# A change to a kernel

A Trainium2 kernel in raw Bass. Each change is traced through the code before it is run; then its result is given, and at the end why.

## The inputs

From the reference program:

~~~python
kernel_name = 'mk_decoder_postln_d1_seqx_r4_331bc4'
~~~

The reference program's inputs, by name, type and shape:

~~~text
x: float32 [16, 112, 1024]
ctx_4096: float32 [16, 375, 1024]
L0_attn_Wqkv: float32 [1024, 768]
L0_attn_bqkv: float32 [768]
L0_attn_Wo: float32 [256, 1024]
L0_attn_bo: float32 [1024]
L0_xattn_Wq: float32 [1024, 1024]
L0_xattn_bq: float32 [1024]
L0_xattn_Wk: float32 [1024, 1024]
L0_xattn_bk: float32 [1024]
L0_ffn_gate_qweight: int32 [128, 2752]
L0_ffn_gate_scales: float32 [8, 2752]
L0_ffn_gate_qzeros: int32 [8, 344]
L0_ffn_gate_g_idx: int32 [1024]
L0_ffn_up_qweight: int32 [128, 2752]
L0_ffn_up_scales: float32 [8, 2752]
L0_ffn_up_qzeros: int32 [8, 344]
L0_ffn_up_g_idx: int32 [1024]
L0_ffn_down_qweight: int32 [344, 1024]
L0_ffn_down_scales: float32 [21, 1024]
L0_ffn_down_qzeros: int32 [21, 128]
L0_ffn_down_g_idx: int32 [2752]
~~~

## The kernel

This version passes the check below. Parts that the changes do not touch are left out, as marked.

~~~python
from contextlib import ExitStack
import numpy as np
import concourse.bass as bass
from concourse import mybir
F32 = mybir.dt.float32
F16 = mybir.dt.float16
BF16 = mybir.dt.bfloat16
I32 = mybir.dt.int32
U32 = mybir.dt.uint32
ALU = mybir.AluOpType
ACT = mybir.ActivationFunctionType
AX = mybir.AxisListType
RMAX = bass.bass_isa.ReduceOp.max
P = 128
EPS = 1e-5
PASSES = ((0, 0), (0, 1), (1, 0))
def decoder_layer(nc, t_in, out):
    x_d, ctx_d = t_in["x"], t_in["ctx_4096"]
    NB, S, D = x_d.shape
    CTX = ctx_d.shape[1]
    HD = t_in["L0_attn_Wo"].shape[0]
    FF = t_in["L0_ffn_gate_qweight"].shape[1]
    GU = t_in["L0_ffn_gate_scales"].shape[0]
    GD = t_in["L0_ffn_down_scales"].shape[0]
    KC = D // P
    HC = HD // P
    GB = 4
    NG = NB // GB
    TG = GB * S
    NT = NB * S
    NI = -(-FF // P)
    FP = NI * P
    LASTC = FF - (NI - 1) * P
    TT = NT // P
    HALF = 512
    CP = [min(P, CTX - c * P) for c in range(-(-CTX // P))]
    CC = len(CP)
    XS = 1024.0
    XF = 256.0
    NP = 4
    NF = NT // 2
    OPS = 7
# ... lines 43 to 49 left out
    h_d = nc.dram_tensor("h_scratch", (TT, P, NI, 2, P), F16).ap()
    tabr_d = nc.dram_tensor("table_scratch", (2, 4 * GU, FF), BF16).ap()
# ... lines 52 to 54 left out
    with ExitStack() as ctx:
        def sem(name):
            return ctx.enter_context(nc.semaphore(name))
        def sb(name, shape, dt):
            return ctx.enter_context(nc.sbuf_tensor(name, shape, dt))
        ARENA = 203 * 1024
        arena = sb("arena", [P, ARENA // 4], F32)
        def carve(byte, shape, dt):
            size = {F32: 4, I32: 4, U32: 4, F16: 2, BF16: 2}[dt]
            n = int(np.prod(shape)) * size
            assert byte % 4 == 0 and n % 4 == 0 and byte + n <= ARENA, (byte, n)
            v = arena[:, byte // 4:(byte + n) // 4]
            if dt is not F32:
                v = v.bitcast(dt)
            if len(shape) == 2:
                v = v.rearrange("p (a b) -> p a b", b=shape[1])
            elif len(shape) == 3:
                v = v.rearrange("p (a b c) -> p a b c", b=shape[1], c=shape[2])
            elif len(shape) == 4:
                v = v.rearrange("p (a b c d) -> p a b c d", b=shape[1], c=shape[2], d=shape[3])
            return v
# ... lines 76 to 79 left out
        at_xt = at_xs + 2 * D * 4
        at_yo = at_xt + KC * TG * 4
# ... lines 82 to 85 left out
        CTXP = CC * P
        at_pt3 = at_ctxt + KC * CTXP * 4
        at_ub = at_pt3 + CC * S * 4
        x2t = carve(at_x2t, [2, KC, NT], F16)
        wk = carve(at_x2t, [KC, D], F32)
        wq = [carve(at_x2t + KC * D * 4 + i * KC * P * 4, [KC, P], F32) for i in range(2)]
        sel = [carve(at_tab + m * 4 * P, [2, P], BF16) for m in range(2)]
        tabc = [carve(at_tab + 8 * P + s * 8 * P, [2, 2 * P], BF16) for s in range(2)]
# ... lines 94 to 152 left out
        assert at_xb + 2 * sum(NX) + 2 + 2 * FP <= at_tab
# ... lines 154 to 156 left out
        wgu = [None, None]
        wgu[0] = carve(at_f, [4 * OPS, 2, P], F16)
        at_f += OPS * 8 * P * 2
        wf32 = carve(at_f, [OPS * HALF], F32)
# ... lines 161 to 166 stand in the diff
        at_f += NT * 4
        wgu[1] = carve(at_f, [4 * OPS, 2, P], F16)
        at_spare = at_f + 8 * D
        at_f += OPS * 8 * P * 2
        wds = [carve(at_f + i * 4 * D, [2, D], F16) for i in range(2)]
        at_f += 8 * D
        h_f = carve(at_f, [TG], F32)
        g_a = [carve(at_f + (1 + i) * TG * 4, [TG], F32) for i in range(2)]
        g_b, g_c, g_d = [carve(at_f + (3 + i) * TG * 4, [TG], F32) for i in range(3)]
        g_act = g_a[0]
        up_c = wf32[:, D:D + TG]
# ... lines 178 to 183 left out
        NWT = 14
# ... lines 185 to 187 left out
        WD_GROUPS = ((0, 4), (4, 7), (7, 11), (11, NWT), (NWT, NWT + 3), (NWT + 3, NI - 2))
        def wd_in(lo, hi):
            if lo >= NWT:
                return wdb[:, lo - NWT:hi - NWT]
            k, first = lo // (NWT // 2), lo // (NWT // 2) * (NWT // 2)
# ... lines 193 to 211 left out
        inv_g, sc_u, inv_d, ghu = col("inv_g"), col("sc_u"), col("inv_d"), col("ghu")
        rowid, nib, four = col("rowid", 1), col("nib", 1), col("masks", KC)
# ... lines 214 to 226 left out
        psum = ctx.enter_context(nc.psum_tensor("psum", [P, 8 * 512], F32))
        bk = [psum[:, i * 512:(i + 1) * 512] for i in range(8)]
# ... lines 229 to 275 left out
        s_y3 = sem("sum3_ready"); s_hi = sem("x2_hi_ready"); s_lo = sem("x2_lo_ready")
        s_x2t = sem("x2T_in"); s_x2f = sem("x2_f32_permuted")
        s_qw = [sem(f"qw_in{i}") for i in range(2)]; s_tc = [sem(f"tabc_in{i}") for i in range(2)]
        s_qd = sem("qw_down_in")
        s_ga = sem("gather_in_psum"); s_wf = sem("weights_f32_ready"); s_dq = sem("dequant_step")
        s_z = sem("no_low_part"); s_wh = sem("weights_hi_ready"); s_wl = sem("weights_lo_ready")
        s_uo = sem("last_up_copied"); s_gp = sem("gate_in_psum"); s_up = sem("up_in_psum")
        s_si = sem("silu_ready"); s_hf = sem("h_f32_ready"); s_hh = sem("h_hi_ready"); s_hl = sem("h_lo_ready")
        s_ho = [sem(f"h_out{i}") for i in range(2)]
# ... lines 285 to 297 left out
        s_wds, WS0 = s_xs[2:4], 16 * NG
# ... lines 299 to 310 left out
        def is_last(i):
            return isinstance(i, int) and i == NI - 1
        def chunk_in(n, c):
            return (32 if c == CC - 1 else 16) * (n + 1)
        def known(n, limit):
            return isinstance(n, int) and n < limit
        def batches(g, has):
            for b in range(GB):
                n = g * GB + b
# ... lines 320 to 325 stand in the diff
        def pair(i, k):
            return [2 * i + k] if i < NP and k < 2 else []
        MIXED_ORDER = (2, 0, 3, 1)
        def half_of(p, i):
            t = MIXED_ORDER[p] if mixed(i) else p
            return t, t // 2, p < 2 if mixed(i) else p % 2 == 0
        T = {}
        @block.vector
        def _(dve):
            for i in range(2):
                dve.sem_inc(s_yout[i], 16)
                dve.sem_inc(s_x1o[i], 16)
                dve.sem_inc(s_ho[i], 32)
                dve.sem_inc(s_fin[i], 16)
            dve.sem_inc(s_hf, 2)
            dve.sem_inc(s_hl, 1)
            dve.sem_inc(s_hh, 1)
# ... lines 343 to 605 left out
            def context_max(n, c):
                dve.wait_ge(s_cx[c], chunk_in(n, c))
                ins = dve.tensor_reduce(cmx[0:CP[c], c:c + 1], cx[0:CP[c], c, :], AX.X, ALU.max,
# ... lines 609 to 616 left out
            def context_factor(n, b, undo=True):
                k = [1]
                def step(ins):
                    ins.then_inc(s_cf, 1)
# ... lines 621 to 629 left out
            def context_lo(n, b, c):
                dve.wait_ge(s_ch, CC * n + c + 1)
                dve.scalar_tensor_tensor(cxp[b % 2][0:CP[c], c, 1, :], cx[0:CP[c], c, :], fc[0:CP[c], b:b + 1],
                                         cxp[b % 2][0:CP[c], c, 0, :], ALU.mult, ALU.subtract).then_inc(s_cl, 1)
            def probs_lo(n):
                dve.wait_ge(s_ph, n + 1)
                for c in range(CC):
# ... lines 637 to 642 stand in the diff
                dve.reciprocal(rc3[0:S, b:b + 1], rs3[0:S, b:b + 1]).then_inc(s_rc3, 1)
# ... lines 644 to 648 left out
                if not known(n, 2):
                    dve.wait_ge(s_lo, n - 1)
                for h in range(2):
                    cols = slice(h * HALF, (h + 1) * HALF)
                    dve.wait_ge(s_at, 2 * n + h + 1)
                    dve.scalar_tensor_tensor(y[:, cols], bk[6 + h][0:S, :], rc3[0:S, b:b + 1],
                                             xr3[0:S, b % 2, cols], ALU.mult, ALU.add).then_inc(s_y3, 1)
# ... lines 656 to 661 left out
            def cross_attention(g, more):
                for b, n, has in batches(g, more):
# ... lines 664 to 668 left out
                    if has(1) and not known(n, 1):
# ... lines 670 to 674 left out
                    probs_lo(n)
# ... lines 676 to 682 stand in the diff
            k = [0]
            def factor_step(ins):
                ins.then_inc(s_fs, 1)
                k[0] += 1
                dve.wait_ge(s_fs, k[0])
            def largest_of_m(lo, hi, to):
                dve.wait_ge(s_me, 2 + hi)
                factor_step(dve.tensor_reduce(mgp[:, to:to + 1], m32[:, lo:hi, :].rearrange("p a b -> p (a b)"), AX.X,
# ... lines 691 to 723 left out
            for c in reversed(range(KC)):
                dve.wait_ge(s_mh, KC - c)
                dve.scalar_tensor_tensor(mp[:, c, 1, :], m32[:, c, :], fm, mp[:, c, 0, :], ALU.mult,
                                         ALU.subtract).then_inc(s_ml, 1)
            dve.wait_ge(s_ub, 1)
            dve.tensor_copy(u_b[0:S, :], psum[0:S, 2048:3072]).then_inc(s_ube, 1)
# ... lines 730 to 734 left out
            cross_attention(0, True)
# ... lines 736 to 772 stand in the diff
                count = CM0 + 3 * (j - NP)
                dve.wait_ge(s_wf, q)
                dve.wait_ge(s_cmb, count + 1)
                dve.tensor_tensor(s1, u1, u2, ALU.add).then_inc(s_cmb, 1)
                dve.tensor_tensor(u1, g1, u1, ALU.subtract)
                dve.wait_ge(s_cmb, count + 2)
# ... lines 779 to 806 stand in the diff
                    dve.scalar_tensor_tensor(xabp[i][0:S, 1, :], tsum[i][0:S, :], XF, xabp[i][0:S, 0, :],
# ... lines 808 to 814 stand in the diff
                for p in pair(i, 0):
                    sum_lo(p)
                hidden(i, 1)
                if more:
                    scaled(q + 1, 1, s_cmb if mixed(i + 1) else None)
                    masked(down_no(i), 2, s, i)
# ... lines 821 to 858 left out
            def mixed_chunk(i, s, e):
# ... lines 860 to 882 left out
                dequant(down_no(i), 2, s, i)
# ... lines 884 to 886 left out
                hidden_f32(i, 2, g_d, g_c)
                hidden_lo(i, 2)
                up_first(v, 1, bank)
# ... lines 890 to 897 stand in the diff
            with dve.Fori(NP // 2, NI // 2 - 1) as e:
# ... lines 899 to 902 left out
            with dve.Fori(0, TT // 2) as e:
                for s in range(2):
# ... lines 905 to 907 left out
                    for c in range(2):
                        cols = slice(c * HALF, (c + 1) * HALF)
# ... lines 910 to 915 left out
        def _(pool):
# ... lines 917 to 963 left out
            def m_chunk(e, i):
# ... lines 965 to 968 left out
                for k, w in enumerate((D // 2, D // 4, D // 8)):
                    pool.wait_ge(s_uc, 4 * m + k + 1)
                    to = part[:, 0:w] if w > P else acc_u[:, bass.ds(m * P, P)]
                    pool.tensor_tensor(to, part[:, 0:w], part[:, w:2 * w], ALU.add).then_inc(s_uc, 1)
                pool.wait_ge(s_uc, 4 * m + 4)
                pool.tensor_tensor(part, wk[:, bass.ds(m, 1), :].rearrange("p o d -> p (o d)"),
                                   bqc[:, bass.ds(m, 1)].to_broadcast([P, D]), ALU.mult).then_inc(s_pu, 1)
# ... lines 976 to 982 left out
            def g_lo(k, y, q):
                t = slice(q * 2 * S, (q + 1) * 2 * S)
                pool.wait_ge(s_ge, k + 1)
                pool.tensor_tensor(gtp[:, 1, y, t], g_f, gtp[:, 0, y, t], ALU.subtract).then_inc(s_gl, 1)
# ... lines 987 to 992 stand in the diff
                        inverse_std(NB + n - 1, S)
# ... lines 994 to 1003 stand in the diff
                g_lo(y, y, 0)
# ... lines 1005 to 1008 left out
            def low_part_of_last(q):
                pool.wait_ge(s_wl, q)
                pool.memset(wds[1][LASTC:P, 1, :], 0.0).then_inc(s_z, 1)
                pool.wait_ge(s_z, 1)
# ... lines 1013 to 1034 stand in the diff
                (one1, one2), (two1, two2) = [
                    [x[0:S, :].rearrange("p (q c) -> p q c", c=KC)[:, :, h * KC // 2:(h + 1) * KC // 2] for h in range(2)]
                    for x in xab]
                three, one, minus_four, two = [tsum[k][0:S, h * HALF:(h + 1) * HALF].rearrange("p (c q) -> p q c", q=P)
# ... lines 1039 to 1041 left out
                pool.tensor_tensor(three, two2, two1, ALU.subtract).then_inc(s_tb, 1)
                pool.tensor_tensor(one, two1, one1, ALU.subtract).then_inc(s_tb, 1)
# ... lines 1044 to 1046 left out
                pool.tensor_tensor(minus_four, one2, two, ALU.subtract).then_inc(s_tb, 1)
# ... lines 1048 to 1077 left out
        def _(act):
# ... lines 1079 to 1134 left out
            def g_out(k, y, q):
                act.wait_ge(s_g, k + 1)
                act.activation(gtp[:, 0, y, q * 2 * S:(q + 1) * 2 * S], bk[2 + y % 2][:, 0:2 * S], ACT.Identity,
                               scale=kg, bias=v2s[:, y:y + 1])
# ... lines 1139 to 1142 left out
            def context_hi(n, b, c):
                if c == 0:
                    act.wait_ge(s_cf, 4 * n + 4)
                act.activation(cxp[b % 2][0:CP[c], c, 0, :], cx[0:CP[c], c, :], ACT.Identity,
                               scale=fc[0:CP[c], b:b + 1]).then_inc(s_ch, 1)
            def x2_hi(n, b):
# ... lines 1149 to 1151 left out
                act.activation(x2f[0:S, :].rearrange("p (c q) -> p c q", c=KC),
                               yo[0:S, b % 2, :].rearrange("p (q c) -> p c q", c=KC), ACT.Identity,
                               scale=XF).then_inc(s_x2f, 1)
                if not known(n, 1):
                    act.wait_ge(s_x2t, 16 * n)
                act.wait_ge(s_x2f, n + 1)
                act.activation(x2p[0:S, 0, :], x2f[0:S, :], ACT.Identity).then_inc(s_hi, 1)
            def probs_hi(n):
                act.wait_ge(s_pt3, n + 1)
# ... lines 1161 to 1166 stand in the diff
                    act.activation(sp_[0:S, 0:CTX], sp_[0:S, 0:CTX], ACT.Exp, bias=nm3[0:S, :],
                                   accum_out=rs3[0:S, b:b + 1]).then_inc(s_ex3, 1)
                    if has(2):
                        g_out(KC + 4 * n + 1, 4 * (b % 2) + 1, 1 - b // 2)
                    probs_hi(n)
                    if has(2):
# ... lines 1173 to 1178 stand in the diff
                        for c in range(CC):
                            context_hi(n + 2, (b + 2) % GB, c)
# ... lines 1181 to 1193 left out
            act.activation(c0[0:S, :], bk[6][0:S, KC:KC + 1], ACT.Identity).then_inc(s_v2e, 1)
            act.wait_ge(s_fs, T["fm"])
            act.wait_ge(s_me, KC + 2)
            for c in reversed(range(KC)):
                if c < KC - 2:
                    act.wait_ge(s_ml, KC - 2 - c)
                act.activation(mp[:, c, 0, :], m32[:, c, :], ACT.Identity, scale=fm).then_inc(s_mh, 1)
            act.wait_ge(s_fs, T["g"])
            act.wait_ge(s_tabo, 16 * 12)
            act.wait_ge(s_selo, 16)
            for y in range(KC):
                g_out(y, y, 0)
                if y == 0:
                    act.wait_ge(s_t, T["sel"])
                if y < CC:
                    context_hi(1, 1, y)
            g_out(KC, 0, 1)
            cross_attention(0, True)
# ... lines 1212 to 1246 stand in the diff
                    if p:
                        act.wait_ge(s_tt[i], TT0 + 16 * p)
                    act.activation(xabp[i][0:S, 0, :], tsum[i][0:S, :], ACT.Identity, scale=XF).then_inc(s_th, 1)
            def high_sums(q, s):
                act.wait_ge(s_wf, q + 1)
                high_of_operands(s, 4, OPS)
# ... lines 1253 to 1259 stand in the diff
                    sum_hi(p)
                hidden(i, 1)
                if more and not mixed(i + 1):
                    high_part(q + 1, 1 - s, 1)
# ... lines 1264 to 1267 left out
                hidden(i, 2)
# ... lines 1269 to 1279 left out
            def mixed_chunk(i, s, e):
# ... lines 1281 to 1290 left out
                hidden_hi(i, 1)
# ... lines 1292 to 1295 left out
                high_part(down_no(i), s, 2, e)
                act.wait_ge(s_ad, AD0 + 7 * v + 5)
                silu(2, g_c)
                act.wait_ge(s_ad, AD0 + 7 * v + 6)
# ... lines 1300 to 1307 stand in the diff
            with act.Fori(NP // 2, NI // 2 - 1) as e:
                for s in range(2):
# ... lines 1310 to 1313 left out
        def _(pe):
            def transposed_rows(g, places):
                for k in places:
# ... lines 1317 to 1321 left out
                    for b in range(GB):
                        mm = pe.transpose(bk[xt_bank[k % 4]][:, b * S:(b + 1) * S], xs[0:S, b, KC - 1 - k::KC],
                                          ident[0:S, 0:S])
                    mm.then_inc(s_xt, 1)
            def product(out, pairs, last=None):
                for k, (a, r) in enumerate(pairs):
                    mm = pe.matmul(out, a, r, start=(k == 0), stop=(k == len(pairs) - 1))
                return mm
            pe.wait_ge(s_const, 4)
            def self_attention(g, more):
                pe.wait_ge(s_xl, KC * (g + 1))
                if known(g, 1):
                    for c in reversed(range(KC)):
                        pe.wait_ge(s_wpl, KC - c)
                        for f in range(2):
                            for w, a in PASSES:
                                mm = pe.matmul(bk[2 + f][:, 0:TG], wqp[:, c, w, f * P:(f + 1) * P], xtp[:, a, c, :],
# ... lines 1339 to 1429 left out
            for h in range(2):
                mm = pe.matmul(psum[0:S, 2048 + h * HALF:2048 + (h + 1) * HALF], ones[:].to_broadcast([P, S]),
# ... lines 1432 to 1440 left out
            def logits(n, b):
# ... lines 1442 to 1444 left out
                product(bk[5][0:S, 0:CTX], [(gtp[:, w, c, b * S:(b + 1) * S], cxt[b % 2][:, a, c, 0:CTX])
                                            for c in range(KC) for w, a in PASSES]).then_inc(s_l, 1)
            def probs_t(n):
# ... lines 1448 to 1450 left out
                for r in range(CC):
                    mm = pe.transpose(bk[4][0:CP[r], r * P:r * P + S], sp_[0:S, r * P:r * P + CP[r]],
                                      ident[0:S, 0:S])
                mm.then_inc(s_pt3, 1)
            def attended(n, b):
                pe.wait_ge(s_pl, n + 1)
                if known(n, 1):
                    pe.wait_ge(s_v2e, 1)
                    pe.wait_ge(s_cf, 4 + 1)
                else:
                    pe.wait_ge(s_y3, 2 * n)
# ... lines 1462 to 1477 stand in the diff
                    g_chunk(KC + 4 * n + 4)
            pe.wait_ge(s_me, KC + 2)
            pe.wait_ge(s_x1t[0], 32)
            for c in reversed(range(KC)):
                pe.wait_ge(s_ml, KC - c)
                for y in range(2):
                    for w, a in PASSES:
                        mm = pe.matmul(bk[2 + y][:, 0:2 * S], mp[:, c, w, y * P:(y + 1) * P], x1t[:, a, c, 0:2 * S],
                                       start=(c == KC - 1 and (w, a) == PASSES[0]),
                                       stop=(c == 0 and (w, a) == PASSES[-1]))
                    if c == 0:
                        mm.then_inc(s_g, 1)
            for k in range(2, KC + 1):
                g_chunk(k)
# ... lines 1492 to 1516 stand in the diff
            def gather_down(q, i):
                pe.wait_ge(s_sc, 16 * (i + 1))
                free_banks(q)
                for h in range(2):
                    for k, base in enumerate((2048, 3072)):
                        rows_ = slice(64 * k, 64 * k + 64)
                        mm = pe.matmul(psum[:, base + h * HALF:base + (h + 1) * HALF], selc[rows_, :],
# ... lines 1524 to 1542 stand in the diff
                        gather_gu(3 * i + 3, 1, 1 - s, e + s)
                    if t == (3 if joint else 2):
                        gather_down(down_no(i), i)
            WEIGHTS = dict(G1=0, G2=1, S3=2, U2=3, S1=4, S2=5, S4=6)
            def rows_operand(name, a, c, b):
                cols = slice(b * TG, (b + 1) * TG)
# ... lines 1549 to 1553 left out
            def seventh(out, s, weights, rows_, b):
                at = 4 * WEIGHTS[weights]
                product(out, [(wgu[s][:, at + c, w, :], rows_operand(rows_, a, c, b))
                              for c in range(KC // 2) for w, a in PASSES]).then_inc(s_pr, 1)
            def mixed_chunk(i, s, e):
                last = known(i, NI) and i == NI - 2
                for b in range(2):
# ... lines 1561 to 1569 left out
                    if b == 0:
# ... lines 1571 to 1574 left out
                        pe.wait_ge(s_wl, 3 * i + 1)
# ... lines 1576 to 1583 left out
                    if b == 0 and not last:
                        gather_gu(3 * i + 3, 1, 1 - s, e + s)
                    pe.wait_ge(s_cp, CP0 + v + 1)
                    seventh(bank[0], s, "S4", "X22", b)
                    pe.wait_ge(s_ad, AD0 + 7 * v + 1)
# ... lines 1589 to 1600 stand in the diff
            for i in range(2):
                pe.wait_ge(s_tt[i], TT0 + 4 * NB)
            with pe.Fori(NP // 2, NI // 2 - 1) as e:
# ... lines 1604 to 1611 left out
            def down_chunk(s, i, c):
                passes = PASSES if i < NI - 1 else ((0, 0), (1, 0))
                for w, a in passes:
                    mm = pe.matmul(bk[2 * s + c], ht[s][:, i, a, :], weights_of(i, w, c),
                                   start=(i == 0 and (w, a) == PASSES[0]), stop=(i == NI - 1 and (w, a) == passes[-1]))
                return mm
            def first_tile():
                pe.wait_ge(s_hf, 4 * NI + 1)
                for i in range(NI):
# ... lines 1621 to 1626 left out
                    for c in range(2):
                        if i == 0 and c == 1:
                            pe.wait_ge(s_hf, 4 * NI + 2)
                        mm = down_chunk(0, i, c)
# ... lines 1631 to 1649 left out
        def _(sp):
# ... lines 1651 to 1777 left out
            def load_x2t(n):
# ... lines 1779 to 1786 stand in the diff
                        if has(2):
                            load_ctx(n + 2, c)
                        if c == 0 and not known(n, 1):
                            store_x2(n - 1, (b + 1) % 2)
                    if has(1):
                        if not known(n, 1):
# ... lines 1793 to 1796 left out
                        for c in range(CC):
# ... lines 1798 to 1804 stand in the diff
                    if has(2):
                        sp.wait_ge(s_y3, 2 * (n + 1))
# ... lines 1807 to 1822 stand in the diff
            cross_attention(NG - 1, False)
            def load_down(i, w):
                rows8 = t_in["L0_ffn_down_qweight"][bass.ds(i * (P // 8), w // 8), :]
                for at in range(0, P, w):
                    sp.dma_start(wbuf_d.bitcast(I32)[at:at + w, :], rows8.unsqueeze(1).to_broadcast([w // 8, 8, D])
                                 ).then_inc(s_qd, 16)
                sp.dma_start(selc, seld_d[bass.ds(i, 1)].rearrange("o q c -> q (o c)")).then_inc(s_sc, 16)
            def load_first_tile():
                sp.wait_ge(s_ho[0], 32 * NI)
                sp.dma_start(ht[0][:, 0:NI - 1], h_d[0, :, 0:NI - 1]).then_inc(s_h0, 16)
            def store_wd(i, s):
                sp.dma_start(wd_d[bass.ds(i, 1)].rearrange("o p x -> p (o x)"),
                             wds[s].rearrange("p l d -> p (l d)")).then_inc(s_wds[s], 16)
            def load_wd(k):
                lo, hi = WD_GROUPS[k]
                sp.dma_start(wd_in(lo, hi).rearrange("p i l d -> p i (l d)"),
                             wd_d[lo:hi].rearrange("i p x -> p i x")).then_inc(s_wdl[k], 16)
# ... lines 1840 to 1852 left out
            def store_h(i, u):
                half = slice(u * TT // 2, (u + 1) * TT // 2)
                for l in range(2):
                    of = h_st[:, l, u * NT // 2:(u + 1) * NT // 2].rearrange("p (t c) -> p t c", c=P)
                    to = h_d[half, :, bass.ds(i, 1), l, :].rearrange("t p o c -> p t (o c)")
# ... lines 1858 to 1966 left out
    arrays, t_in = {}, {}
# ... lines 1968 to 1970 left out
        t_in[name] = nc.dram_tensor(f"in_{name}", a.shape, _mybir.dt.from_np(a.dtype), kind="ExternalInput").ap()
# ... lines 1972 to 1975 left out
~~~

## The check

Each version is built for the chip and then run in the instruction-level simulator with its race detector on. The run must end, and the outputs must be finite and agree with the reference within bounds. A version can fail by a data race, a semaphore race, a deadlock, NaN or inf, wrong values, a read of memory that it has not written, or a refusal by the build. The simulator fills memory that was never written with NaN and refuses most reads of bytes that still belong to an earlier tile.

## Change 1, to the kernel above

~~~diff
--- before.py
+++ after.py
@@ -161,6 +161,8 @@
         at_f += OPS * HALF * 4
         qw = [[carve(at_f + (s * 2 + m) * 4 * P, [P], U32) for m in range(2)] for s in range(2)]
         at_f += 16 * P
+        qw_first = [carve(at_xt + KC * CTXP * 4 + m * 4 * P, [P], U32) for m in range(2)]
+        assert at_xt + KC * CTXP * 4 + 8 * P <= at_yo
         wbuf_d = carve(at_f, [D], F32)
         at_f += 4 * D
         h_st = carve(at_f, [2, NT], F16)
@@ -320,6 +322,8 @@
                 yield b, n, (lambda k, b=b: has or b + k < GB)
         def mixed(i):
             return not isinstance(i, int) or NP <= i < NI - 1
+        def strips_of(q):
+            return psum[:, 0:2048] if known(q, 2) else psum[:, 2048:4096]
         def mixed_banks(s, b):
             return [bk[(2 * s + 3 * b + k) % 4][:, 0:TG] for k in range(4)]
         NPAIR = NB // 2
@@ -637,6 +641,60 @@
                     ins = dve.scalar_tensor_tensor(pt3[0:CP[c], 1, c, :], bk[4][0:CP[c], c * P:c * P + S], XS,
                                                    pt3[0:CP[c], 0, c, :], ALU.mult, ALU.subtract)
                 ins.then_inc(s_pl, 1)
+            def masked(q, kind, s, e):
+                if kind < 2:
+                    w = wf32[:, kind * D:(kind + 1) * D]
+                    dve.wait_ge(s_qw[s], 32 * (e + 1))
+                    if not isinstance(q, int) or q >= 2:
+                        dve.wait_ge(s_wh, q - 1)
+                        dve.wait_ge(s_wl, q - 1)
+                    words = qw_first if known(q, 2) else qw[s]
+                    dve.tensor_tensor(w.bitcast(U32).rearrange("p (j n) -> p j n", j=8),
+                                      words[kind].unsqueeze(1).to_broadcast([P, 8, P]),
+                                      four.bitcast(U32).unsqueeze(2).to_broadcast([P, 8, P]),
+                                      ALU.bitwise_and).then_inc(s_dq, 1)
+                else:
+                    w = wbuf_d
+                    dve.wait_ge(s_qd, 16 * (NI + 1) if is_last(e) else 16 * (e + 1))
+                    dve.tensor_scalar(w.bitcast(U32), w.bitcast(U32), nib.bitcast(U32), 15,
+                                      ALU.logical_shift_right, ALU.bitwise_and).then_inc(s_dq, 1)
+            def scaled(q, kind, done=None):
+                w = wbuf_d if kind == 2 else wf32[:, kind * D:(kind + 1) * D]
+                scales, zeros = psum[:, 2048:3072], psum[:, 3072:4096]
+                if kind < 2:
+                    w = w.rearrange("p (k r c) -> p r k c", k=2, r=4)
+                    strips = strips_of(q).rearrange("p (r k h c) -> p r k h c", r=4, k=2, h=2)
+                    scales, zeros = strips[:, :, :, 0, :], strips[:, :, :, 1, :]
+                dve.wait_ge(s_ga, q + 1)
+                dve.wait_ge(s_dq, 2 * q + 1)
+                dve.tensor_tensor(w, w.bitcast(U32), zeros, ALU.subtract).then_inc(s_dq, 1)
+                dve.wait_ge(s_dq, 2 * q + 2)
+                dve.tensor_tensor(w, w, scales, ALU.mult).then_inc(s_wf if done is None else done, 1)
+            def dequant(q, kind, s, e):
+                masked(q, kind, s, e)
+                scaled(q, kind)
+            def hidden_f32(i, p, up, gate):
+                n = LASTC if is_last(i) else P
+                dve.wait_ge(s_si, 4 * i + p + 1)
+                dve.wait_ge(s_hh, 4 * i + p + 1)
+                dve.wait_ge(s_hl, 4 * i + p + 1)
+                dve.scalar_tensor_tensor(h_f[0:n, :], up[0:n, :], sc_u[0:n, :], gate[0:n, :], ALU.mult,
+                                         ALU.mult).then_inc(s_hf, 1)
+            def hidden_lo(i, p):
+                n = LASTC if is_last(i) else P
+                t, u, first = half_of(p, i)
+                if first:
+                    dve.wait_ge(s_ho[u], 32 * (i + 1))
+                dve.wait_ge(s_hh, 4 * i + p + 2)
+                cols = slice(t * TG, (t + 1) * TG)
+                dve.tensor_tensor(h_st[0:n, 1, cols], h_f[0:n, :], h_st[0:n, 0, cols], ALU.subtract).then_inc(s_hl, 1)
+            def hidden(i, t):
+                if is_last(i):
+                    dve.wait_ge(s_uo, t + 1)
+                else:
+                    dve.wait_ge(s_up, 4 * i + t + 1)
+                hidden_f32(i, t, up_c if is_last(i) else bk[2 + t % 2][:, 0:TG], g_act)
+                hidden_lo(i, t)
             def add_attended(n, b):
                 y = yo[0:S, b % 2, :]
                 dve.wait_ge(s_ex3, n + 1)
@@ -676,7 +734,13 @@
                     if has(2):
                         context_max(n + 2, 1)
                         context_max(n + 2, 2)
+                    if known(n, NB) and n == NB - 2:
+                        dequant(0, 0, 0, 0)
+                    if known(n, NB) and n == NB - 1:
+                        hidden(0, 0)
                     add_attended(n, b)
+                    if known(n, NB) and n == NB - 2:
+                        dequant(1, 1, 0, 0)
                     if has(2):
                         context_largest(n + 2)
                         context_factor(n + 2, (b + 2) % GB)
@@ -736,37 +800,6 @@
             with dve.Fori(1, NG - 1) as g:
                 cross_attention(g, True)
             cross_attention(NG - 1, False)
-            def masked(q, kind, s, e):
-                if kind < 2:
-                    w = wf32[:, kind * D:(kind + 1) * D]
-                    dve.wait_ge(s_qw[s], 32 * (e + 1))
-                    if not isinstance(q, int) or q >= 2:
-                        dve.wait_ge(s_wh, q - 1)
-                        dve.wait_ge(s_wl, q - 1)
-                    dve.tensor_tensor(w.bitcast(U32).rearrange("p (j n) -> p j n", j=8),
-                                      qw[s][kind].unsqueeze(1).to_broadcast([P, 8, P]),
-                                      four.bitcast(U32).unsqueeze(2).to_broadcast([P, 8, P]),
-                                      ALU.bitwise_and).then_inc(s_dq, 1)
-                else:
-                    w = wbuf_d
-                    dve.wait_ge(s_qd, 16 * (NI + 1) if is_last(e) else 16 * (e + 1))
-                    dve.tensor_scalar(w.bitcast(U32), w.bitcast(U32), nib.bitcast(U32), 15,
-                                      ALU.logical_shift_right, ALU.bitwise_and).then_inc(s_dq, 1)
-            def scaled(q, kind, done=None):
-                w = wbuf_d if kind == 2 else wf32[:, kind * D:(kind + 1) * D]
-                scales, zeros = psum[:, 2048:3072], psum[:, 3072:4096]
-                if kind < 2:
-                    w = w.rearrange("p (k r c) -> p r k c", k=2, r=4)
-                    strips = psum[:, 2048:4096].rearrange("p (r k h c) -> p r k h c", r=4, k=2, h=2)
-                    scales, zeros = strips[:, :, :, 0, :], strips[:, :, :, 1, :]
-                dve.wait_ge(s_ga, q + 1)
-                dve.wait_ge(s_dq, 2 * q + 1)
-                dve.tensor_tensor(w, w.bitcast(U32), zeros, ALU.subtract).then_inc(s_dq, 1)
-                dve.wait_ge(s_dq, 2 * q + 2)
-                dve.tensor_tensor(w, w, scales, ALU.mult).then_inc(s_wf if done is None else done, 1)
-            def dequant(q, kind, s, e):
-                masked(q, kind, s, e)
-                scaled(q, kind)
             def weight_sums(q, j):
                 part = [wf32[:, k * HALF:(k + 1) * HALF] for k in range(OPS)]
                 g1, g2, u1, u2, s1, s2, s4 = part
@@ -779,28 +812,6 @@
                 dve.tensor_tensor(s2, s1, g1, ALU.subtract).then_inc(s_cmb, 1)
                 dve.wait_ge(s_cmb, count + 3)
                 dve.tensor_tensor(s4, g2, s2, ALU.subtract).then_inc(s_wf, 1)
-            def hidden_f32(i, p, up, gate):
-                n = LASTC if is_last(i) else P
-                dve.wait_ge(s_si, 4 * i + p + 1)
-                dve.wait_ge(s_hh, 4 * i + p + 1)
-                dve.wait_ge(s_hl, 4 * i + p + 1)
-                dve.scalar_tensor_tensor(h_f[0:n, :], up[0:n, :], sc_u[0:n, :], gate[0:n, :], ALU.mult,
-                                         ALU.mult).then_inc(s_hf, 1)
-            def hidden_lo(i, p):
-                n = LASTC if is_last(i) else P
-                t, u, first = half_of(p, i)
-                if first:
-                    dve.wait_ge(s_ho[u], 32 * (i + 1))
-                dve.wait_ge(s_hh, 4 * i + p + 2)
-                cols = slice(t * TG, (t + 1) * TG)
-                dve.tensor_tensor(h_st[0:n, 1, cols], h_f[0:n, :], h_st[0:n, 0, cols], ALU.subtract).then_inc(s_hl, 1)
-            def hidden(i, t):
-                if is_last(i):
-                    dve.wait_ge(s_uo, t + 1)
-                else:
-                    dve.wait_ge(s_up, 4 * i + t + 1)
-                hidden_f32(i, t, up_c if is_last(i) else bk[2 + t % 2][:, 0:TG], g_act)
-                hidden_lo(i, t)
             def sum_lo(p):
                 for i in (1, 0):
                     dve.wait_ge(s_th, TH0 + 2 * p + 2 - i)
@@ -808,7 +819,8 @@
                                              ALU.mult, ALU.subtract).then_inc(s_tl, 1)
             def chunk(i, s, e, more):
                 q = 3 * i + 2
-                hidden(i, 0)
+                if not known(i, 1):
+                    hidden(i, 0)
                 if more:
                     dequant(q, 0, 1 - s, e + s)
                     masked(q + 1, 1, 1 - s, e + s)
@@ -890,8 +902,6 @@
                 summed(v, 7)
                 hidden_f32(i, 3, g_b, g_a[1])
                 hidden_lo(i, 3)
-            dequant(0, 0, 0, 0)
-            dequant(1, 1, 0, 0)
             normalise(NB - 1, (NB - 1) % 2)
             for i in range(NP):
                 chunk(i, i % 2, i // 2, True)
@@ -987,6 +997,20 @@
             def x2_lo(n):
                 pool.wait_ge(s_hi, n + 1)
                 pool.tensor_tensor(x2p[0:S, 1, :], x2f[0:S, :], x2p[0:S, 0, :], ALU.subtract).then_inc(s_lo, 1)
+            def low_of_operands(s, lo, hi):
+                dst = wgu[s][:, lo * 4:hi * 4, :, :]
+                return pool.tensor_tensor(dst[:, :, 1, :], wf32[:, lo * HALF:hi * HALF].rearrange("p (c n) -> p c n", n=P),
+                                          dst[:, :, 0, :], ALU.subtract)
+            def low_part(q, s, kind, sums=False):
+                pool.wait_ge(s_wh, q + 1)
+                if kind == 2:
+                    ins = pool.tensor_tensor(wds[s][:, 1, :], wbuf_d, wds[s][:, 0, :], ALU.subtract)
+                elif sums:
+                    low_of_operands(s, 4, OPS)
+                    ins = low_of_operands(s, 2, 4)
+                else:
+                    ins = low_of_operands(s, 2 * kind, 2 * kind + 2)
+                ins.then_inc(s_wl, 1)
             def cross_attention(g, more):
                 for b, n, has in batches(g, more):
                     if not known(n, 1):
@@ -994,10 +1018,14 @@
                     if has(2):
                         for k in range(3):
                             g_lo(KC + 4 * n + k, 4 * (b % 2) + k, 1 - b // 2)
+                    if known(n, NB) and n == NB - 1:
+                        low_part(1, 0, 1)
                     if not known(n, 1):
                         x2_lo(n - 1)
                     if has(2):
                         g_lo(KC + 4 * n + 3, 4 * (b % 2) + 3, 1 - b // 2)
+                    if known(n, NB) and n == NB - 2:
+                        low_part(0, 0, 0)
             pool.wait_ge(s_mm, 2)
             pool.partition_all_reduce(magr, mag, P, RMAX).then_inc(s_mf, 1)
             for y in range(KC):
@@ -1013,22 +1041,6 @@
                 pool.wait_ge(s_wh, q + 1)
                 pool.tensor_tensor(wds[1][0:LASTC, 1, :], wbuf_d[0:LASTC, :], wds[1][0:LASTC, 0, :],
                                    ALU.subtract).then_inc(s_wl, 1)
-            def low_of_operands(s, lo, hi):
-                dst = wgu[s][:, lo * 4:hi * 4, :, :]
-                return pool.tensor_tensor(dst[:, :, 1, :], wf32[:, lo * HALF:hi * HALF].rearrange("p (c n) -> p c n", n=P),
-                                          dst[:, :, 0, :], ALU.subtract)
-            def low_part(q, s, kind, sums=False):
-                pool.wait_ge(s_wh, q + 1)
-                if kind == 2:
-                    ins = pool.tensor_tensor(wds[s][:, 1, :], wbuf_d, wds[s][:, 0, :], ALU.subtract)
-                elif sums:
-                    low_of_operands(s, 4, OPS)
-                    ins = low_of_operands(s, 2, 4)
-                else:
-                    ins = low_of_operands(s, 2 * kind, 2 * kind + 2)
-                ins.then_inc(s_wl, 1)
-            for m in range(2):
-                low_part(m, 0, m)
             inverse_std(2 * NB - 1, S)
             x2_lo(NB - 1)
             def row_sums(p):
@@ -1161,6 +1173,33 @@
                 for c in range(CC):
                     ins = act.activation(pt3[0:CP[c], 0, c, :], bk[4][0:CP[c], c * P:c * P + S], ACT.Identity, scale=XS)
                 ins.then_inc(s_ph, 1)
+            def high_of_operands(s, lo, hi):
+                return act.activation(wgu[s][:, lo * 4:hi * 4, 0, :],
+                                      wf32[:, lo * HALF:hi * HALF].rearrange("p (c n) -> p c n", n=P), ACT.Identity)
+            def high_part(q, s, kind, stored=None):
+                act.wait_ge(s_wf, q + 1)
+                if kind == 2:
+                    if stored is not None:
+                        act.wait_ge(s_wds[s], WS0 + 16 * stored)
+                    act.activation(wds[s][:, 0, :], wbuf_d, ACT.Identity).then_inc(s_wh, 1)
+                else:
+                    high_of_operands(s, 2 * kind, 2 * kind + 2).then_inc(s_wh, 1)
+            def hidden_hi(i, p):
+                n = LASTC if is_last(i) else P
+                t, u, first = half_of(p, i)
+                if first:
+                    act.wait_ge(s_ho[u], 32 * (i + 1))
+                act.wait_ge(s_hf, 4 * i + p + 3)
+                act.activation(h_st[0:n, 0, t * TG:(t + 1) * TG], h_f[0:n, :], ACT.Identity).then_inc(s_hh, 1)
+            def hidden(i, t):
+                joint = is_last(i)
+                n = LASTC if joint else P
+                act.wait_ge(s_gp, 4 * (i if i < NP else NP) + t + 1)
+                act.wait_ge(s_hf, 4 * i + t + 2)
+                act.activation(g_act[0:n, :], bk[t % 2][0:n, 0:TG], ACT.Silu, scale=inv_g[0:n, :]).then_inc(s_si, 1)
+                if joint:
+                    act.activation(up_c[0:n, :], bk[t % 2][P - n:P, 0:TG], ACT.Identity).then_inc(s_uo, 1)
+                hidden_hi(i, t)
             def cross_attention(g, more):
                 for b, n, has in batches(g, more):
                     act.wait_ge(s_lm, n + 1)
@@ -1173,6 +1212,11 @@
                         g_out(KC + 4 * n + 2, 4 * (b % 2) + 2, 1 - b // 2)
                     if not known(n, 1):
                         x2_hi(n - 1, b + 1)
+                    if known(n, NB) and n == NB - 2:
+                        for m in range(2):
+                            high_part(m, 0, m)
+                    if known(n, NB) and n == NB - 1:
+                        hidden(0, 0)
                     if has(2):
                         g_out(KC + 4 * n + 3, 4 * (b % 2) + 3, 1 - b // 2)
                         act.wait_ge(s_at, 2 * n + 2)
@@ -1212,35 +1256,8 @@
             with act.Fori(1, NG - 1) as g:
                 cross_attention(g, True)
             cross_attention(NG - 1, False)
-            def high_of_operands(s, lo, hi):
-                return act.activation(wgu[s][:, lo * 4:hi * 4, 0, :],
-                                      wf32[:, lo * HALF:hi * HALF].rearrange("p (c n) -> p c n", n=P), ACT.Identity)
-            def high_part(q, s, kind, stored=None):
-                act.wait_ge(s_wf, q + 1)
-                if kind == 2:
-                    if stored is not None:
-                        act.wait_ge(s_wds[s], WS0 + 16 * stored)
-                    act.activation(wds[s][:, 0, :], wbuf_d, ACT.Identity).then_inc(s_wh, 1)
-                else:
-                    high_of_operands(s, 2 * kind, 2 * kind + 2).then_inc(s_wh, 1)
             def silu(p, gate, n=P):
                 act.activation(gate[0:n, :], gate[0:n, :], ACT.Silu, scale=inv_g[0:n, :]).then_inc(s_si, 1)
-            def hidden_hi(i, p):
-                n = LASTC if is_last(i) else P
-                t, u, first = half_of(p, i)
-                if first:
-                    act.wait_ge(s_ho[u], 32 * (i + 1))
-                act.wait_ge(s_hf, 4 * i + p + 3)
-                act.activation(h_st[0:n, 0, t * TG:(t + 1) * TG], h_f[0:n, :], ACT.Identity).then_inc(s_hh, 1)
-            def hidden(i, t):
-                joint = is_last(i)
-                n = LASTC if joint else P
-                act.wait_ge(s_gp, 4 * (i if i < NP else NP) + t + 1)
-                act.wait_ge(s_hf, 4 * i + t + 2)
-                act.activation(g_act[0:n, :], bk[t % 2][0:n, 0:TG], ACT.Silu, scale=inv_g[0:n, :]).then_inc(s_si, 1)
-                if joint:
-                    act.activation(up_c[0:n, :], bk[t % 2][P - n:P, 0:TG], ACT.Identity).then_inc(s_uo, 1)
-                hidden_hi(i, t)
             def sum_hi(p):
                 for i in (1, 0):
                     act.wait_ge(s_tb, TB0 + 4 * p + 4 - 2 * i)
@@ -1253,7 +1270,8 @@
                 high_of_operands(s, 2, 4).then_inc(s_wh, 1)
             def chunk(i, s, more):
                 q = 3 * i + 2
-                hidden(i, 0)
+                if not known(i, 1):
+                    hidden(i, 0)
                 if more:
                     high_part(q, 1 - s, 0)
                 for p in pair(i, 0):
@@ -1300,8 +1318,6 @@
                 silu(3, g_a[1])
                 hidden_hi(i, 2)
                 hidden_hi(i, 3)
-            for m in range(2):
-                high_part(m, 0, m)
             x2_hi(NB - 1, 1)
             for i in range(NP):
                 chunk(i, i % 2, True)
@@ -1462,16 +1478,55 @@
                 for h in range(2):
                     product(bk[6 + h][0:S, :], [(pt3[0:CP[r], w, r, :], cxp[b % 2][0:CP[r], r, a, h * HALF:(h + 1) * HALF])
                                                 for r in range(CC) for w, a in PASSES]).then_inc(s_at, 1)
+            def free_banks(q):
+                if not isinstance(q, int) or q > 0:
+                    pe.wait_ge(s_wf, q)
+            def gather_strips(q, pieces):
+                free_banks(q)
+                for j in range(8):
+                    r, k = j % 4, j // 4
+                    rows_ = slice(32 * r, 32 * r + 32)
+                    out = strips_of(q)[:, 512 * r + 256 * k:512 * r + 256 * k + 256]
+                    for m, table, lo, hi in pieces:
+                        to, of = out, table[rows_, m, :]
+                        if hi - lo < P:
+                            to = out.rearrange("p (h c) -> p h c", h=2)[:, :, lo:hi]
+                            of = of.rearrange("p (h c) -> p h c", h=2)[:, :, 0:hi - lo]
+                        mm = pe.matmul(to, sel[m][rows_, k, :], of, start=True, stop=True)
+                mm.then_inc(s_ga, 1)
+            def gather_gu(q, m, s, e):
+                pe.wait_ge(s_tc[s], 128 * (e + 1))
+                gather_strips(q, [(m, tabc[s], 0, P)])
+            def chunk_product(i, s, t, m, done):
+                cols = slice(t * TG, (t + 1) * TG)
+                if t == 0:
+                    pe.wait_ge(s_wl, max(3 * i, 1) + m)
+                product(bk[2 * m + t % 2][:, 0:TG],
+                        [(wgu[s][:, m * KC + c, w, :], x2t[:, a, c, cols])
+                         for c in range(KC) for w, a in PASSES]).then_inc(done, 1)
             def cross_attention(n):
                 b = n % GB
                 logits(n, b)
+                if n == NB - 1:
+                    pe.wait_ge(s_x2t, 16 * (NB - GB))
+                    free_banks(2)
+                    chunk_product(0, 0, 0, 0, s_gp)
                 if n + 2 < NB:
                     g_chunk(KC + 4 * n + 1)
                     g_chunk(KC + 4 * n + 2)
                 probs_t(n)
                 if n + 2 < NB:
                     g_chunk(KC + 4 * n + 3)
+                if n == NB - 2:
+                    pe.wait_ge(s_t, T["sel"])
+                    pe.wait_ge(s_re, NB)
+                    pe.wait_ge(s_ge, KC * NB // 2)
+                    gather_gu(0, 0, 0, 0)
+                if n == NB - 1:
+                    chunk_product(0, 0, 0, 1, s_up)
                 attended(n, b)
+                if n == NB - 2:
+                    gather_gu(1, 1, 0, 0)
                 if n + 2 < NB:
                     largest_of_context(n + 2)
                 if n + 3 < NB:
@@ -1492,25 +1547,6 @@
             pe.wait_ge(s_ube, 1)
             for n in range(NB):
                 cross_attention(n)
-            def free_banks(q):
-                if not isinstance(q, int) or q > 0:
-                    pe.wait_ge(s_wf, q)
-            def gather_strips(q, pieces):
-                free_banks(q)
-                for j in range(8):
-                    r, k = j % 4, j // 4
-                    rows_ = slice(32 * r, 32 * r + 32)
-                    out = psum[:, 2048 + 512 * r + 256 * k:2048 + 512 * r + 256 * k + 256]
-                    for m, table, lo, hi in pieces:
-                        to, of = out, table[rows_, m, :]
-                        if hi - lo < P:
-                            to = out.rearrange("p (h c) -> p h c", h=2)[:, :, lo:hi]
-                            of = of.rearrange("p (h c) -> p h c", h=2)[:, :, 0:hi - lo]
-                        mm = pe.matmul(to, sel[m][rows_, k, :], of, start=True, stop=True)
-                mm.then_inc(s_ga, 1)
-            def gather_gu(q, m, s, e):
-                pe.wait_ge(s_tc[s], 128 * (e + 1))
-                gather_strips(q, [(m, tabc[s], 0, P)])
             def gather_last(q, s, e):
                 pe.wait_ge(s_tc[s], 128 * (e + 1))
                 gather_strips(q, [(m, tabc[s], m * LASTC, (m + 1) * LASTC) for m in range(2)])
@@ -1524,19 +1560,17 @@
                                        tab_d[rows_, h * HALF:(h + 1) * HALF], start=True, stop=True)
                 mm.then_inc(s_ga, 1)
             def chunk(i, s, e, more):
-                pe.wait_ge(s_wl, max(3 * i, 1))
                 joint = is_last(i)
-                for t in range(4):
-                    cols = slice(t * TG, (t + 1) * TG)
+                for t in range(1 if known(i, 1) else 0, 4):
                     if t == 3:
                         pe.wait_ge(s_x2t, 16 * NB)
                     pe.wait_ge(s_hf, 4 * i + t + 1)
-                    for m, done in ((0, s_gp), (1, s_up))[:1 if joint else 2]:
-                        if t == 0 and m == 1:
-                            pe.wait_ge(s_wl, max(3 * i, 1) + 1)
-                        product(bk[2 * m + t % 2][:, 0:TG],
-                                [(wgu[s][:, m * KC + c, w, :], x2t[:, a, c, cols])
-                                 for c in range(KC) for w, a in PASSES]).then_inc(done, 1)
+                    chunk_product(i, s, t, 0, s_gp)
+                    if i == 0 and t == 1:
+                        pe.wait_ge(s_y3, 2 * NB)
+                        gather_gu(2, 0, 1, 0)
+                    if not joint:
+                        chunk_product(i, s, t, 1, s_up)
                     if t == 0 and more:
                         gather_gu(3 * i + 2, 0, 1 - s, e + s)
                     if t == 1 and more:
@@ -1589,12 +1623,7 @@
                     seventh(bank[1], s, "G2", "X21", b)
                     pe.wait_ge(s_ad, AD0 + 7 * v + 4)
                     seventh(bank[2], s, "U2", "T4", b)
-            pe.wait_ge(s_y3, 2 * NB)
-            pe.wait_ge(s_t, T["sel"])
             pe.wait_ge(s_tin[2], 32)
-            gather_gu(0, 0, 0, 0)
-            gather_gu(1, 1, 0, 0)
-            pe.wait_ge(s_x2t, 16 * (NB - GB))
             for i in range(NP):
                 chunk(i, i % 2, i // 2, True)
             pe.wait_ge(s_hf, 4 * NP + 2)
@@ -1779,8 +1808,22 @@
                 sp.wait_ge(s_lo, n + 1)
                 sp.dma_start_transpose(x2t.rearrange("p l k t -> p (l k) t")[:, :, bass.ds(n * S, S)],
                                        x2p[0:S, :, :].rearrange("p l d -> p (l d)")).then_inc(s_x2t, 16)
+            def load_chunk(i, s, w):
+                for m, name in enumerate(("gate", "up")):
+                    to = qw[s][m][:, 0:w] if w == P else qw[s][0][:, m * w:(m + 1) * w]
+                    if known(i, 1):
+                        to = qw_first[m]
+                    sp.dma_start(to, t_in[f"L0_ffn_{name}_qweight"][:, bass.ds(i * P, w)].bitcast(
+                        U32)).then_inc(s_qw[s], 16)
+                for r in range(4):
+                    for lo, hi in ((0, 3 * GU), (3 * GU, 4 * GU)):
+                        at = 0 if lo == 0 else P
+                        sp.dma_start(tabc[s][32 * r + lo:32 * r + hi, :, at:at + w],
+                                     tabr_d[:, lo:hi, bass.ds(i * P, w)].rearrange("m g c -> g m c")).then_inc(s_tc[s], 16)
             def cross_attention(g, more):
                 for b, n, has in batches(g, more):
+                    if known(n, NB) and n == NB - 2:
+                        load_chunk(0, 0, P)
                     for c in range(CC):
                         if has(1):
                             sp.wait_ge(s_cl, CC * (n + 1) + c + 1)
@@ -1798,7 +1841,6 @@
                             load_cxt(c, (b + 1) % 2)
                     if not has(1):
                         sp.wait_ge(s_l, NB)
-                        load_chunk(0, 0, P)
                         load_chunk(1, 1, P)
                     if not known(n, 1):
                         load_x2t(n - 1)
@@ -1807,16 +1849,6 @@
                         load_residual(n + 2, (b + 2) % GB)
                     if known(n, 3):
                         load_x1t(5 + n)
-            def load_chunk(i, s, w):
-                for m, name in enumerate(("gate", "up")):
-                    to = qw[s][m][:, 0:w] if w == P else qw[s][0][:, m * w:(m + 1) * w]
-                    sp.dma_start(to, t_in[f"L0_ffn_{name}_qweight"][:, bass.ds(i * P, w)].bitcast(
-                        U32)).then_inc(s_qw[s], 16)
-                for r in range(4):
-                    for lo, hi in ((0, 3 * GU), (3 * GU, 4 * GU)):
-                        at = 0 if lo == 0 else P
-                        sp.dma_start(tabc[s][32 * r + lo:32 * r + hi, :, at:at + w],
-                                     tabr_d[:, lo:hi, bass.ds(i * P, w)].rearrange("m g c -> g m c")).then_inc(s_tc[s], 16)
             cross_attention(0, True)
             with sp.Fori(1, NG - 1) as g:
                 cross_attention(g, True)
~~~

### Trace

1. The hunks in order:
- Layout: `qw_first`, two [128] U32 tiles at `at_xt + KC * CTXP * 4`, with an assert against `at_yo`.
- `strips_of(q)`: banks 0-3 for q 0 and 1, banks 4-7 otherwise.
- DVE: the dequant and hidden helpers move up. `dequant(0)` and `dequant(1)` surround `add_attended(NB-2)`, and `hidden(0, 0)` precedes `add_attended(NB-1)`. The old calls go.
- Pool: `low_part(0)` at n = NB-2, `low_part(1)` at NB-1.
- ACT: both `high_part`s at NB-2, `hidden(0, 0)` at NB-1.
- PE: gathers 0 and 1 at NB-2, products t = 0 of chunk 0 at NB-1, and gather 2 inside chunk 0 at t = 1. The old waits on `s_y3`, `s_t` and `s_x2t` move.
- SP: `load_chunk(0, 0, P)` goes from the last trip to the start of NB-2.

2. Names and symbolic trips. `known(n, NB) and n == NB - 2` is true only for Python integers, which `cross_attention(NG - 1, False)` yields. In the Fori over g, n is no integer, so nothing is added. For g = 0, n is 0 to 3. Each moved helper stands before its first call. `known(q, 2)` is false for a symbolic q. This closes.

3. Numbers. Four column groups `t` of TG give NT = 4·TG, so NG = 4 and NB = 16. `KC = D // P` is 8 with D = 1024. The trips of interest are n = 14 and 15.

4. Do gathers 0 and 1 hit banks 0-3 while others read them? Banks 2 and 3 hold g products, read by ACT in `g_out(k, …)`. The last has k = KC + 4·13 + 3 = 63, issued at n = 13. PE waits `s_ge` ≥ KC·NB/2 = 64, the count of all g chunks. `largest_of_context` last runs at n = 13 for batch 15, and `s_re` ≥ 16 stands before the gather. Its increments are in left-out lines, but a count of NB matches one increment per batch. ACT also runs `context_hi(15)` at n = 13, after `s_cf`, before its exponent of batch 14. The waits precede the first gather write.

5. Gather and dequant by hand. Gather 0 gives `s_ga` 1. DVE `masked(0)` waits `s_qw[0]` ≥ 32, two DMAs of 16, all from the first load; `s_dq` becomes 1, then 2, then `s_wf` 1. PE runs `attended(14)` and then `free_banks(1)` waits `s_wf` ≥ 1, so gather 1 overwrites strips only after both readers. DVE dequant(1) after `add_attended(14)` takes `s_dq` to 3, waits 3, then 4, and gives `s_wf` 2. Each threshold has one producer. `s_tc[0]` gets 8 DMAs = 128, and the wait is 128. The counts are exact.

6. Could trip 14 deadlock? SP issues `load_chunk(0)` first, with no wait. PE needs logits(14), probs_t(14) and the gather. DVE's dequant(0) needs that gather and the `s_qw[0]` loads of `load_chunk(0)`. `attended(14)` needs `s_pl` 15, made by `probs_lo(14)` before dequant(0), and context parts prepared in earlier trips. ACT does `x2_hi(13)` before its high parts, then stalls for `s_wf` 2, which needs DVE after `add_attended(14)`. That waits `s_at` and `s_lo` ≥ 13, which is `x2_lo(12)`. Pool does `x2_lo(13)` before `low_part(0)`, so SP's `load_x2t(13)` is not blocked. No cycle appears.

7. Trip 15. PE: logits(15), `s_x2t` ≥ 192, `free_banks(2)`, product into bank 0 after `s_wl` ≥ 1. `x2_hi(n)` waits `s_x2t` ≥ 16n, so x2T DMAs are serial and 192 means batches 0-11 landed. Next come probs_t(15), the product into bank 2 after `s_wl` ≥ 2, and attended(15). Pool's `low_part(1)` needs `s_wh` 2 from ACT's trip 14. ACT does `x2_hi(14)`, needing `s_x2t` 224 from `load_x2t(13)`, then `hidden(0, 0)`: `s_gp` ≥ 1 and `s_hf` ≥ 2, its initial value. DVE's hidden waits `s_si` 1 and `s_up` 1, both fed by PE work ahead of attended(15). `hidden_hi` waits `s_hf` 3, and `hidden_lo` waits `s_hh` 2. The chain ends, provided `normalise(14)` stands in the left-out start of the DVE trip, as `x2_hi(n - 1)` already demands.

8. Is an `s_hf` guard lost for t = 0 of chunk 0? It was `s_hf` ≥ 1 against an initial 2, so it held nothing. t = 1 waits 2 and uses banks 1 and 3. t = 2 reuses banks 0 and 2 after `s_hf` 3, which follows the silu read and the up read. Bank reuse is ordered.

9. Gather 2 targets banks 4-7, which hold logits, probability transposes and attended rows. `pe.wait_ge(s_y3, 2 * NB)` stands directly before it, and 32 is reached after both halves of `add_attended(15)` have read banks 6 and 7. The bank 4 reads by `probs_hi(15)` and `probs_lo(15)` precede `attended(15)` through `s_pl`; the bank 5 read precedes the exponent's output that `probs_t` takes. Gather 3 follows at the end of t = 1 with `s_wf` ≥ 3, from dequant(2) at DVE chunk 0. Since t = 0 is skipped there, gather 2 is issued once. `s_tc[1]` comes from `load_chunk(1)`, after `s_l` ≥ 16, already met.

10. Thresholds in `chunk_product`: chunk 1 gate has q = 2 and `s_wl` ≥ 3; up has q = 3 and 4. The old values were 3i and 3i + 1, the same. The joint chunk runs m = 0 only, as before.

11. `pe.wait_ge(s_tin[2], 32)` now follows gathers 0 and 1. Do they need it? They read `sel`, covered by `T["sel"]`, and `tabc`, covered by `s_tc`. `gather_down` also reads `tab_d`, and it remains after the wait. Which table `s_tin[2]` covers is in left-out lines.

12. Arena aliasing. `qw_first` lies past a KC·CTXP·4 piece at `at_xt`, the size of one `cxt` buffer, so batch 15's context rows are avoided; with CC = 3 its start is 12288 bytes in, and the assert keeps 1024 bytes below `at_yo`. The old `qw` load waited for `s_l` = NB, and `qw[1]` still does. `wf32` and `wgu[0]` are written after logits(14), and `h_st`, `h_f`, `g_a` after logits(15), since `s_gp` 1 follows it in PE order. Whether they share bytes with `gtp`, `pt3`, `cxp` or `yo` depends on left-out lines 76-156. No printed line shows an overlap.

13. Operands: VectorE takes at most one PSUM input in each moved form (strips, or `up` from bank 2 or 3), `g_act` is SBUF, Pool touches SBUF only. These agree with the Trainium skill's PSUM page, which bars GpSimd from PSUM and limits VectorE to one PSUM tensor input.

14. Weighing: semaphore counts, bank reuse and queue orders close on printed lines. The riskiest new access is gather 0 into banks 0-3, closed by `s_ge` ≥ 64 and `s_re` ≥ 16. The remaining risk is an unordered arena overlap for the early writes of `wgu[0]`, `wf32` and `h_st`, which would be a race. The forecast is that the version passes.

Verdict before the run: it passes the check (chance of passing: 73 in 100).

### Result

The version passed the check. It also gave the right result on a Trainium2 chip.

## Why change 1 passed

A near version deadlocked:

~~~text
DeadlockException: Deadlock detected!
simulate(): machine quiescent with 9 timeline(s) still parked — deadlock:
  Core 0: DVE waits for PE, PE waits for SP, SP waits for DVE.
  The program has branches, so an instruction said to be still to come may never run.
  Core 0: DVE is stuck at I-1848 (EventSemaphore, just before kernel.py:670): gather_in_psum (Sem231) is 2 and must be >= 3. PE I-8240 (Matmult, kernel.py:1495) would add 1, but comes 8 instructions after I-8232, where PE is stuck; 20 more instructions would add to it.
[cut]
~~~

From that version to this one:

~~~diff
--- before.py
+++ after.py
@@ -1569,5 +1569,5 @@
                     if i == 0 and t == 1:
                         pe.wait_ge(s_y3, 2 * NB)
-                        gather_gu(2, 0, 1, 1)
+                        gather_gu(2, 0, 1, 0)
                     if not joint:
                         chunk_product(i, s, t, 1, s_up)
~~~

The place that could most easily break is the early third gather. In `chunk`, t = 0 is skipped for chunk 0, so the loop's `gather_gu(3 * i + 2, 0, 1 - s, e + s)` no longer runs there. Its stand-in is `gather_gu(2, 0, 1, 0)`, the same arguments for i = s = e = 0.

`gather_gu` waits `s_tc[s]` ≥ `128 * (e + 1)`. `load_chunk(1, 1, P)` makes 4 × 2 table DMAs of 16 each, exactly 128 on `s_tc[1]`. SP issues it after `s_l` reaches NB, which does not depend on chunk 0. With last argument 0 the wait is 128 and is met.

The near version passed 1, so PE needed 256. That requires a second load into slot 1, which SP had not issued. DVE stood in `scaled(2, 0)` at `dve.wait_ge(s_ga, q + 1)`: `gather_in_psum` is 2 and must be ≥ 3. The message puts the increment of PE I-8240 after I-8232, where PE is stuck; that is likely the `s_tc[1]` wait. SP waited for DVE, likely before refilling slot 1; that wait is left out.

The deciding rule comes from the code: a threshold may not exceed what can be issued before the waiter moves. Writes of gather 2 into banks 4-7 are held by `pe.wait_ge(s_y3, 2 * NB)`.

The trace in hindsight. The forecast was right. Step 9 decided it: gather 2 is issued once and its tables come from `load_chunk(1)`. It never wrote out the threshold, 128 × (0 + 1) = 128 against 8 × 16 = 128; step 5 did that count only for slot 0. Step 4 rested on left-out increments of `s_re`, step 7 on the place of `normalise(14)`, and step 12 on left-out offsets for the claim that batch 15's context rows are avoided. The result settles these doubts for the checked run: no race, no overlap and no early table read was reported, and the chip's result was right.

To carry over. When a gather inside a loop is replaced by a peeled call with literal arguments, evaluate the loop's expressions for that trip and compare the resulting semaphore threshold with the increments the loader can issue before the waiter moves.
